# A change to a kernel

A Trainium2 kernel in raw Bass. Each change is traced through the code before it is run; then its result is given, and at the end why.

## The inputs

From the reference program:

~~~python
kernel_name = 'mk_decoder_preln_d2_seqx_r4_c434d9'
~~~

The reference program's inputs, by name, type and shape:

~~~text
x: float32 [4, 512, 512]
ctx_512: float32 [4, 512, 128]
L0_attn_Wq_down: float32 [512, 256]
L0_attn_Wq_up: float32 [256, 512]
L0_attn_Wkv_down: float32 [512, 357]
L0_attn_Wkv_up: float32 [341, 768]
L0_attn_Wo: float32 [512, 512]
L0_attn_gq: float32 [256]
L0_attn_gkv: float32 [341]
L0_ffn_norm_w: float32 [512]
L0_ffn_gate_w: float32 [32, 512]
L0_ffn_w13: float32 [32, 512, 512]
L0_ffn_w2: float32 [32, 256, 512]
L0_ffn_shared_gate_w: float32 [512, 256]
L0_ffn_shared_up_w: float32 [512, 256]
L0_ffn_shared_down_w: float32 [256, 512]
L1_attn_W_Q: float32 [16, 512, 128]
L1_attn_W_K: float32 [16, 512, 128]
L1_attn_W_V: float32 [16, 512, 128]
L1_attn_W_O: float32 [16, 128, 512]
L1_attn_b_Q: float32 [16, 128]
L1_attn_b_K: float32 [16, 128]
L1_attn_b_V: float32 [16, 128]
L1_attn_b_O: float32 [512]
L1_xattn_W: float32 [1, 256]
L1_xattn_b: float32 [1]
L1_ffn_w_gate: float32 [2048, 512]
L1_ffn_w_up: float32 [2048, 512]
L1_ffn_w_down: float32 [512, 2048]
~~~

## The kernel

This version passes the check below. Parts that the changes do not touch are left out, as marked.

~~~python
from contextlib import ExitStack
import numpy as np
import concourse.bass as bass
from concourse import mybir
from concourse.alu_op_type import AluOpType as ALU
ACT = mybir.ActivationFunctionType
F32 = mybir.dt.float32
FR = mybir.dt.float32r
BF16 = mybir.dt.bfloat16
F16 = mybir.dt.float16
U32 = mybir.dt.uint32
AX = mybir.AxisListType
B, S, D = 4, 512, 512
# ... lines 14 to 22 left out
        self.nc, self.of = nc, {}
# ... lines 24 to 33 left out
        self.of = {}
class Own:
    def __init__(self, sem):
        self.sem, self.n = sem, 0
    def inc(self, inst):
        inst.then_inc(self.sem, 1)
        self.n += 1
        return self.n
def stage_end(nc, G, S, last=False):
    G.stage += 1
    for e in (nc.tensor, nc.scalar, nc.vector, nc.gpsimd):
        e.drain().then_inc(G.arrived, 1)
    sp = nc.sync
    sp.wait_ge(G.arrived, 4 * G.stage)
    if last:
        return
    S.clear(sp)
    sp.drain().then_inc(G.go, 1)
    for e in (nc.tensor, nc.scalar, nc.vector, nc.gpsimd, sp):
        e.wait_ge(G.go, G.stage)
def ln_stats_dve(e, S, dv, G, tiles, eps=1e-5):
    t0, t1 = tiles[0], tiles[-1] + 1
    for i in tiles:
        t = dv.inc(e.bn_stats(G.st[:, i, :], G.X[:, i, :]))
    for i in tiles:
        e.wait_ge(dv.sem, t)
        u = dv.inc(e.bn_aggr(G.mv[:, i, :], G.st[:, i, :]))
    e.wait_ge(dv.sem, u)
    e.tensor_scalar(G.ve[:, t0:t1], G.mv[:, t0:t1, 1:2].rearrange("p a b -> p (a b)"), eps, None, ALU.add).then_inc(S["ln_var"], 1)
def ln_rstd_pool(e, S, G, tiles, n):
    t0, t1 = tiles[0], tiles[-1] + 1
    e.wait_ge(S["ln_var"], n)
    e.tensor_tensor(G.rs[:, t0:t1], G.ve[:, t0:t1], G.nhalf[:, 0:t1 - t0], ALU.pow).then_inc(S["ln_rstd"], 1)
def ln_apply(e, G, i, dst):
    return e.tensor_scalar(dst, G.X[:, i, :], G.mv[:, i, 0:1], G.rs[:, i:i + 1], ALU.subtract, ALU.mult)
def four(v):
    return v.rearrange("p (k n) -> p k n", k=4)
class LatentOrder:
# ... lines 72 to 78 stand in the diff
                self.fill[s, p] = self.place(s, p)
                if p == 0 and 0 <= s < self.N:
                    order.append(("row", s))
                order += self.fill[s, p]
        self.index = {u: k for k, u in enumerate(order)}
# ... lines 84 to 91 stand in the diff
        return [("w", b - 1, y) for y in range(4)] if 0 < b < B - 1 else []
    def place(self, s, p):
        b, r = divmod(s, 4)
        if s == -1:
            v = self.project(0)["v"]
            return [v[2]] if p == 0 else [v[3]] if p == 2 else []
        if s == self.N:
# ... lines 99 to 112 stand in the diff
        if kind == "row":
            return "a_rows", n[0] + 1
        if kind in ("kr", "ssn", "ivq", "ivk"):
            return {"kr": "a_krp", "ssn": "a_ssv", "ivq": "a_ivq", "ivk": "a_ivk"}[kind], n[0] + 1
        if kind == "kv":
            return ("a_kv", 2 * n[0] + n[1] + 1) if n[1] < 2 else ("a_kr", n[0] + 1)
        if kind in ("cq", "qa", "qb", "qs", "kn"):
            return {"cq": "a_cq", "qa": "a_qa", "qb": "a_qb", "qs": "a_qs", "kn": "a_kn"}[kind], 2 * n[0] + n[1] + 1
        return {"x": "a_xT", "v": "a_V", "w": "a_X"}[kind], 4 * n[0] + n[1] + 1
LATENT = LatentOrder()
A_SCALE = float(1 / np.sqrt(np.float32(32)))
def latent_memory(sb):
    M = Mem()
    M.rope = sb("a_rope", [128, 2690])
    M.wqd, M.wkd = sb("a_wqd", [128, 4, 256]), sb("a_wkd", [128, 4, 384])
    M.wq, M.wqs = sb("a_wq", [128, 2, 512]), sb("a_wqs", [128, 2, 256])
    M.wkn, M.wv, M.wo = sb("a_wkn", [128, 3, 256]), sb("a_wv", [128, 3, 512]), sb("a_wo", [128, 4, 512])
    M.gq, M.gk = sb("a_gq", [128, 2]), sb("a_gk", [128, 3])
    M.xn, M.xT = sb("a_xn", [128, 2, 512]), sb("a_xT", [128, 4, 512])
    M.cq, M.sq = sb("a_cq", [128, 2, 512]), sb("a_sq", [128, 2, 512])
    M.kv, M.sk = sb("a_kv", [128, 3, 512]), sb("a_sk", [128, 3, 512])
    M.ssv, M.iv = sb("a_ssv", [128, 8]), sb("a_iv", [128, 2, 8])
    M.dgq, M.dgk = sb("a_dgq", [128, 4, 128]), sb("a_dgk", [128, 4, 128])
    M.cosi, M.sini, M.ivk = sb("a_cosi", [128, 2, 512]), sb("a_sini", [128, 2, 512]), sb("a_ivk", [128, 2, 512])
    M.qs, M.kr = sb("a_qs", [128, 2, 512]), sb("a_kr", [128, 2, 512])
    M.QT, M.KT = sb("a_QT", [128, 4, 512]), sb("a_KT", [128, 4, 512])
    M.V = sb("a_V", [128, 2, 4, 512])
    M.P, M.acc = sb("a_P", [128, 2, 4, 512]), sb("a_acc", [128, 4, 384])
    M.mx, M.r1, M.m3 = sb("a_mx", [128, 4, 4]), sb("a_r1", [128, 4, 4]), sb("a_m3", [128, 4, 4, 32], BF16)
    M.mr = sb("a_mr", [128, 2, 512], BF16)
    M.rec, M.o = sb("a_rec", [128, 512]), sb("a_o", [128, 4, 512])
    return M
def latent_sp(e, S, a, M, G):
    x = [a["x"][b].rearrange("(t p) d -> p t d", p=128) for b in range(B)]
    e.dma_start(G.X[:, 0, :], x[0][:, 0, :]).then_inc(S["x0_0"], 16)
    e.dma_start(G.cst[:, :], a["cst"]).then_inc(S["cst"], 16)
# ... lines 149 to 157 left out
    for n, w in (("wkn", M.wkn), ("wv", M.wv)):
        e.dma_start(w[:, 0:2, :], a[n][0:256, :].rearrange("(k p) n -> p k n", p=128)).then_inc(S["a_wk"], 16)
        e.dma_start(w[0:85, 2, :], a[n][256:341, :]).then_inc(S["a_wk"], 16)
# ... lines 161 to 164 left out
def latent_pe(e, S, M, G):
    ps, O = G.ps, LATENT
    def spare(use):
# ... lines 168 to 172 left out
        kind = use[0]
# ... lines 174 to 188 left out
        elif kind == "cq":
# ... lines 190 to 195 left out
        elif kind == "kv":
# ... lines 197 to 199 left out
                t = e.matmul(bank, M.wkd[:, k, m * 128:m * 128 + 128], M.xT[:, k, :], start=k == 0, stop=k == 3)
            t.then_inc(S["a_kvp"], 1)
        elif kind == "kr":
            e.wait_ge(S["a_kr"], b + 1)
            e.matmul(bank, M.rope[96:128, 2560:2688], M.kv[96:128, 2, :], start=True, stop=True).then_inc(S["a_krm"], 1)
        elif kind == "ssn":
            e.wait_ge(S["a_sum2"], b + 1)
            for t_i in range(4):
                e.matmul(bank[:, t_i:t_i + 1], M.sq[:, 0, t_i * 128:t_i * 128 + 128], G.ones[:, 0:1], start=True, stop=True)
                t = e.matmul(bank[:, 4 + t_i:5 + t_i], M.sk[:, 0, t_i * 128:t_i * 128 + 128], G.ones[:, 0:1], start=True, stop=True)
            t.then_inc(S["a_ssn"], 1)
        elif kind == "ivq":
            e.wait_ge(S["a_dgq"], b + 1)
            e.matmul(bank, G.ones, M.dgq[:, :, :].rearrange("p t n -> p (t n)"), start=True, stop=True).then_inc(S["a_ivqp"], 1)
        elif kind == "ivk":
            e.wait_ge(S["a_dgk"], b + 1)
            e.matmul(bank, G.ones, M.dgk[:, :, :].rearrange("p t n -> p (t n)"), start=True, stop=True).then_inc(S["a_ivkp"], 1)
        elif kind in ("qa", "qs", "qb"):
            t_i = use[2]
            w, c = {"qa": (M.wq, 2 * t_i), "qb": (M.wq, 2 * t_i + 1), "qs": (M.wqs, t_i)}[kind]
            e.wait_ge(S["a_cq"], 2 * b + 2)
            e.wait_ge(S["a_wq"], 32)
            for k in range(2):
                t = e.matmul(bank, w[:, k, c * 128:c * 128 + 128], M.cq[:, k, :], start=k == 0, stop=k == 1)
            t.then_inc(S["a_" + kind + "p"], 1)
        elif kind == "kn":
            t_i = use[2]
            e.wait_ge(S["a_kv2"], b + 1)
            e.wait_ge(S["a_kv"], 2 * b + 2)
            e.wait_ge(S["a_wk"], 64)
            for k in range(3):
                w = 128 if k < 2 else 85
                t = e.matmul(bank, M.wkn[0:w, k, t_i * 128:t_i * 128 + 128], M.kv[0:w, k, :], start=k == 0, stop=k == 2)
            t.then_inc(S["a_knp"], 1)
        elif kind == "v":
# ... lines 235 to 240 stand in the diff
            t.then_inc(S["a_vp"], 1)
        else:
            y = use[2]
            e.wait_ge(S["a_o"], 4 * b + 4)
            e.wait_ge(S["a_wout"], 16)
            for k in range(4):
                t = e.matmul(bank, M.o[:, k, y * 128:y * 128 + 128], M.wo[:, k, :], start=k == 0, stop=k == 3)
            t.then_inc(S["a_wp"], 1)
    def scores(g, j):
        b, c = divmod(g, 4)
        if j == 0:
            e.wait_ge(S["a_QT"], g + 1)
            e.wait_ge(S["a_KT"], g + 1)
        if g and j == 0:
            if g >= 2:
                e.wait_ge(S["a_ex"], 3 * (g - 1))
            else:
                e.wait_ge(S["a_mx"], 3)
        elif g:
            e.wait_ge(S["a_ex"], 3 * (g - 1) + j)
        elif j:
            e.wait_ge(S["a_mx"], j)
        for q, c0 in (((3, 0),), ((2, 0), (0, 384)), ((1, 0),))[j]:
            w = 128 * (q + 1)
            for i in range(4):
                e.matmul(ps[:, i, c0:c0 + w], M.QT[32 * i:32 * i + 32, c, q * 128:q * 128 + 128], M.KT[32 * i:32 * i + 32, c, 0:w], start=True, stop=False)
            for i in range(4):
                t = e.matmul(ps[:, i, c0 + w - 128:c0 + w], G.identb, G.maskb, start=False, stop=True)
        t.then_inc(S["a_S"], 1)
    def turned(g, j):
        b, c = divmod(g, 4)
        if j == 0:
            e.wait_ge(S["a_rows"], g + 1)
        if g + 1 < O.N:
            e.wait_ge(S["a_mx"], 3 * (g + 1) + j + 1)
# ... lines 276 to 310 left out
    for use in O.first:
        spare(use)
    e.wait_ge(S["cb"], 1)
    for s in range(-1, O.N + 1):
        for p in range(6):
            j = p // 2
            if p % 2 == 0:
                if s + 1 < O.N:
                    scores(s + 1, j)
                if p == 0 and 0 <= s < O.N:
                    spare(("row", s))
# ... lines 322 to 329 left out
            for use in O.fill[s, p]:
                spare(use)
# ... lines 332 to 335 left out
        elif y == 2:
            e.wait_ge(S["a_ex"], 3 * O.N)
        if y == 0:
            e.wait_ge(S["a_o"], O.N - 1)
        for k in range(3):
            e.matmul(ps[:, (6, 7, 0, 1)[y], :], M.xT[:, k, y * 128:y * 128 + 128], M.wo[:, k, :], start=k == 0, stop=False)
    e.wait_ge(S["a_o"], O.N)
    for y in range(4):
        e.matmul(ps[:, (6, 7, 0, 1)[y], :], M.xT[:, 3, y * 128:y * 128 + 128], M.wo[:, 3, :], start=False, stop=True).then_inc(S["a_wp"], 1)
def latent_act(e, S, M, G):
    ps, O = G.ps, LATENT
    def spare(use):
        bank = ps[:, 6 + O.index[use] % 2, :]
        kind = use[0]
        if kind == "row":
            g = use[1]
            e.wait_ge(S["a_rowp"], g + 1)
            if g >= 2:
                e.wait_ge(S["a_T"], 3 * (g - 1))
            e.activation(M.mr[:, g % 2, :], bank.bitcast(BF16)[:, 0:512], ACT.Copy).then_inc(S["a_rows"], 1)
            return
        b = use[1]
        if kind == "x":
            t_i = use[2]
            e.wait_ge(S["a_xTp"], 4 * b + t_i + 1)
            if b:
                e.wait_ge(S["a_kvp"], 3 * b)
            e.activation(M.xT[:, :, t_i * 128:t_i * 128 + 128], four(bank), ACT.Copy).then_inc(S["a_xT"], 1)
        elif kind == "cq":
            m = use[2]
            e.wait_ge(S["a_cqp"], 2 * b + m + 1)
            e.wait_ge(S["a_g"], 32)
            if b:
                e.wait_ge(S["a_qbp"], 2 * b)
                e.wait_ge(S["a_ssn"], b)
            e.activation(M.sq[:, m, :], bank, ACT.Square)
# ... lines 372 to 378 stand in the diff
                e.wait_ge(S["a_ssn"], b)
            if m < 2:
                e.activation(M.sk[:, m, :], bank, ACT.Square)
                e.activation(M.kv[:, m, :], bank, ACT.Copy, scale=M.gk[:, m:m + 1]).then_inc(S["a_kv"], 1)
            else:
                e.activation(M.sk[0:85, 2, :], bank[0:85, :], ACT.Square)
                e.activation(M.kv[0:85, 2, :], bank[0:85, :], ACT.Copy, scale=M.gk[0:85, 2:3]).then_inc(S["a_kv2"], 1)
        elif kind == "kr":
            e.wait_ge(S["a_krm"], b + 1)
            if b:
                e.wait_ge(S["a_KT"], 4 * b)
            else:
                e.wait_ge(S["a_rope"], 16)
            e.activation(M.kr[:, 0, :], bank, ACT.Copy, scale=M.rope[:, 2688:2689])
            e.activation(M.kr[:, 1, :], bank, ACT.Copy, scale=M.rope[:, 2689:2690]).then_inc(S["a_krp"], 1)
        elif kind == "ivk":
            e.wait_ge(S["a_ivkp"], b + 1)
            if b:
                e.wait_ge(S["a_kn"], 2 * b)
            e.activation(M.ivk[:, 0, :], bank, ACT.Copy, scale=M.rope[:, 2689:2690])
            e.activation(M.ivk[:, 1, :], bank, ACT.Copy, scale=M.rope[:, 2688:2689]).then_inc(S["a_ivk"], 1)
        elif kind == "v":
            t_i = use[2]
            e.wait_ge(S["a_vp"], 4 * b + t_i + 1)
            e.wait_ge(S["a_iv"], b + 1)
            if b >= 2:
                e.wait_ge(S["a_pv"], 12 * (b - 1))
            e.activation(M.V[:, b % 2, t_i, :], bank, ACT.Copy, scale=M.iv[:, b % 2, 4 + t_i:5 + t_i]).then_inc(S["a_V"], 1)
    def exps(g, j):
        n = 3 * g + j
        e.wait_ge(S["a_T"], n + 1)
        if n >= 2:
            e.wait_ge(S["a_pv"], n - 1)
            e.wait_ge(S["a_acc"], 2 * g + 1 if j == 2 else 2 * g - 1 if j == 0 else 2 * g)
        w = (512, 512, 256)[j]
        e.activation(M.P[:, n % 2, :, 0:w], ps[:, 0:4, 0:w], ACT.Exp, scale=A_SCALE).then_inc(S["a_ex"], 1)
    for use in O.first:
        spare(use)
    for s in range(-1, O.N + 1):
        for p in range(6):
            if p == 0 and 0 <= s < O.N:
                spare(("row", s))
            if p % 2 == 1 and 0 <= s < O.N:
                exps(s, p // 2)
            for use in O.fill[s, p]:
                spare(use)
def latent_dve(e, S, M, G):
    ps, O, dv = G.ps, LATENT, Own(S["dve"])
# ... lines 427 to 439 left out
    def spare(use):
        bank = ps[:, 6 + O.index[use] % 2, :]
        kind, b = use[0:2]
        if kind == "x" and b == 0:
            norm(0, use[2])
        elif kind == "kv" and use[2] == 2:
            e.wait_ge(S["a_kv2"], b + 1)
# ... lines 447 to 450 left out
            e.tensor_tensor(M.kv[96:128, 2, :], bank[96:128, :], turn[96:128, :], ALU.mult).then_inc(S["a_kr"], 1)
# ... lines 452 to 466 left out
        elif kind == "qs":
# ... lines 468 to 472 left out
            e.tensor_tensor(M.qs[:, 0, :], bank, M.sini[:, 0, :], ALU.mult)
            e.tensor_tensor(M.qs[:, 1, :], bank, M.sini[:, 1, :], ALU.mult).then_inc(S["a_qs"], 1)
        elif kind in ("qa", "qb"):
            n, c = 2 * b + use[2], 2 * use[2] + (kind == "qb")
# ... lines 477 to 480 left out
        elif kind == "kn":
# ... lines 482 to 514 left out
        e.tensor_tensor(M.m3[:, :, :, 2], M.r1[:, :, :], M.m3[:, :, :, 1], ALU.subtract).then_inc(S["a_m3"], 1)
        peak.last = t
    def first_sums(g):
        e.wait_ge(S["a_pv"], 3 * g + 1)
        e.reciprocal(M.rec[:, 0:128], ps[:, 5, 0:128]).then_inc(S["a_rec0"], 1)
    def settle(g):
        b, c = divmod(g, 4)
        e.wait_ge(S["a_sum"], g + 1)
        t = dv.inc(e.reciprocal(M.rec[:, 128:512], ps[:, 5, 128:512]))
        e.wait_ge(S["a_pv"], 3 * g + 3)
        if 0 < b < B - 1 and c == 0:
            e.wait_ge(S["a_wp"], 4 * b)
        e.wait_ge(dv.sem, t)
        e.wait_ge(S["a_rec0"], g + 1)
        e.tensor_tensor((M.o if b + 1 < B else M.xT)[:, c, :], ps[:, 4, :], M.rec[:, :], ALU.mult).then_inc(S["a_o"], 1)
    e.memset(G.nhalf[:, :], -0.5).then_inc(S["nhalf"], 1)
    for t_i in range(2):
        first_stats(t_i)
    for use in O.first:
        spare(use)
        if use in (("x", 0, 0), ("x", 0, 1)):
            first_stats(use[2] + 2)
        if use == ("x", 0, 3):
            e.wait_ge(S["cst"], 16)
            for j, c in enumerate((C_ID, C_MASK, C_U, C_ONE)):
                t = e.tensor_copy(G.cb[:, j, :], G.cst[:, c:c + 128])
            t.then_inc(S["cb"], 1)
    for s in range(-1, O.N + 1):
        for p in range(6):
            if p % 2 == 0 and s + 1 < O.N:
                peak(s + 1, p // 2)
            for use in O.fill[s, p]:
                spare(use)
            if p == 1 and s >= 1:
                settle(s - 1)
            if p == 4 and 0 <= s < O.N:
# ... lines 551 to 559 stand in the diff
                    norm(b, 2)
                    norm(b, 3)
    for y in range(4):
        i = 4 * (B - 1) + y
        e.wait_ge(S["a_wp"], i + 1)
        e.tensor_tensor(G.X[:, i, :], ps[:, (6, 7, 0, 1)[y], :], G.X[:, i, :], ALU.add).then_inc(S["a_X"], 1)
def latent_pool(e, S, M, G):
# ... lines 567 to 580 stand in the diff
                e.wait_ge(S["a_V"], 4 * (b - 1))
            e.tensor_tensor(M.iv[:, b % 2, :], M.ssv[:, :], G.nhalf[:, 0:8], ALU.pow).then_inc(S["a_iv"], 1)
            e.wait_ge(S["a_iv"], b + 1)
            for n, (dg, done, read) in enumerate(((M.dgq, "a_dgq", "a_ivqp"), (M.dgk, "a_dgk", "a_ivkp"))):
                if b:
                    e.wait_ge(S[read], b)
                e.tensor_tensor(dg[:, :, :], G.ident.unsqueeze(1).broadcast_to([128, 4, 128]),
                                M.iv[:, b % 2, 4 * n:4 * n + 4].unsqueeze(2).broadcast_to([128, 4, 128]), ALU.mult).then_inc(S[done], 1)
        elif kind in ("qa", "qb"):
            n, c = 2 * b + use[2], 2 * use[2] + (kind == "qb")
            e.wait_ge(S["a_" + kind], n + 1)
            e.tensor_tensor(M.QT[:, c, :], M.QT[:, c, :], M.qs[:, c % 2, :], ALU.add).then_inc(S["a_QT"], 1)
        elif kind == "kn":
            n, c = 2 * b + use[2], 2 * use[2]
            e.wait_ge(S["a_kn"], n + 1)
            e.wait_ge(S["a_krp"], b + 1)
            e.tensor_tensor(M.KT[:, c, :], M.KT[:, c, :], M.kr[:, 0, :], ALU.add).then_inc(S["a_KT"], 1)
            e.tensor_tensor(M.KT[:, c + 1, :], M.KT[:, c + 1, :], M.kr[:, 1, :], ALU.add).then_inc(S["a_KT"], 1)
    def gather(g, j):
        n = 3 * g + j
        e.wait_ge(S["a_ex"], n + 1)
        if j == 1:
            if g:
                e.wait_ge(S["a_sum"], g)
            t = po.inc(e.tensor_tensor(M.acc[:, :, :], M.P[:, (n - 1) % 2, :, 128:512], M.P[:, n % 2, :, 0:384], ALU.add))
            e.wait_ge(po.sem, t)
            e.tensor_tensor(M.acc[:, :, 256:384], M.acc[:, :, 256:384], M.P[:, n % 2, :, 384:512], ALU.add).then_inc(S["a_acc"], 1)
        else:
            e.wait_ge(S["a_acc"], 2 * g + 1)
            e.tensor_tensor(M.acc[:, :, 128:384], M.acc[:, :, 128:384], M.P[:, n % 2, :, 0:256], ALU.add).then_inc(S["a_acc"], 1)
    e.memset(M.m3[:, :, :, :], 0.0).then_inc(S["a_m30"], 1)
    e.wait_ge(S["nhalf"], 1)
    for t_i in range(4):
        ln_rstd_pool(e, S, G, range(t_i, t_i + 1), t_i + 1)
    e.wait_ge(S["cst"], 16)
    for use in O.first:
        spare(use)
    for s in range(-1, O.N + 1):
        b = s // 4 + 1
        for p in range(6):
            if p in (3, 5) and 0 <= s < O.N:
# ... lines 622 to 628 stand in the diff
    DEEP = 6
    SCORES = (0, 1, 2)
    RING = (3, 4, 5, 6)
    def __init__(self):
        self.work = [(b, g) for b in range(B) for g in range(8)]
        self.N = len(self.work)
        self.at, self.order = {}, []
        for n in range(-1, self.N + 4):
            for s in range(8):
                self.at[n, s] = self.step(n, s)
                self.order += [u for u in self.at[n, s] if u not in self.FIRST]
                v = 8 * n + s - self.LAG
                if 0 <= v < 8 * self.N:
                    self.order += [("ex", v, 0), ("ex", v, 1)]
        self.index = {u: k for k, u in enumerate(self.order)}
    FIRST = [("keys", 0, t, h) for t in range(4) for h in range(2)][0:4]
    def step(self, n, s):
        if n < 0:
            return [("keys", 0, t, h) for t in range(4) for h in range(2)] + [("one", 0)] if s == 0 else []
        out = []
        if n < self.N:
            b, g = self.work[n]
            if b + 1 < B and 2 <= g <= 5 and s in (0, 7):
                out.append(("keys", b + 1, g - 2, s // 7))
            if s == 1:
                out.append(("one", 2 * n + 1))
            if s == 5 and n + 1 < self.N:
                out.append(("one", 2 * n + 2))
            if s == 7:
                out.append(("top", 2 * n))
        if s == 4 and 1 <= n <= self.N:
            out.append(("top", 2 * n - 1))
        if s == 3 and 0 <= n - 3 < self.N:
            out.append(("settle", n - 3))
        return out
    def bank(self, use):
        if use in self.FIRST:
# ... lines 666 to 671 left out
        kind, r = use[0:2]
# ... lines 673 to 677 left out
CROSS = CrossOrder()
def cross_memory(sb):
    M = Mem()
    M.xn = sb("b_xn", [128, 2, 4, 512])
    M.QG = sb("b_QG", [128, 3, 4, 4, 64])
    M.Q = sb("b_Q", [128, CROSS.DEEP, 512], FR)
    M.C = sb("b_C", [128, 2, 4, 128])
    M.KS = sb("b_KS", [128, 2, 8, 2, 64])
    M.KT, M.V = sb("b_KT", [128, 2, 8, 512], FR), sb("b_V", [128, 2, 4, 8, 32])
    M.PT = sb("b_PT", [128, 2, 2, 4, 512])
    M.mx, M.nr, M.top = sb("b_mx", [128, 2, 4, 2]), sb("b_nr", [128, 2, 128]), sb("b_tops", [128, 4, 128], FR)
    M.rv, M.tmp = sb("b_rv", [128, 2, 4, 4]), sb("b_tmp", [128, 2, 4, 4, 16])
    M.OT = sb("b_OT", [128, 2, 512])
# ... lines 691 to 723 left out
def cross_pe(e, S, M, G):
    ps, O = G.ps, CROSS
# ... lines 726 to 731 left out
    def spare(use):
        bank = ps[:, O.bank(use), :] if use in O.FIRST else room(use)
        kind = use[0]
# ... lines 735 to 790 left out
    for n in range(-1, O.N + 4):
        for s in range(8):
            t = 8 * n + s
            v = t - O.LAG
            for use in O.at[n, s]:
                spare(use)
# ... lines 797 to 806 left out
def cross_act(e, S, M, G):
    ps, O = G.ps, CROSS
    def spare(use):
        kind, bank = use[0], ps[:, O.bank(use), :]
# ... lines 811 to 827 left out
    for use in O.at[-1, 0]:
        spare(use)
    for n in range(O.N + 4):
        j = n - 3
        for s in range(8):
            for use in O.at[n, s]:
                spare(use)
# ... lines 835 to 848 left out
    ps, O, dv = G.ps, CROSS, Own(S["dve"])
# ... lines 850 to 901 left out
def cross_pool(e, S, M, G):
    O, po = CROSS, Own(S["pool"])
    e.memset(M.KS[:, :, :, :, 48:64], 0.0)
    t = po.inc(e.memset(M.V[:, :, :, :, 16:32], 0.0))
    e.wait_ge(po.sem, t)
# ... lines 907 to 910 left out
    po.inc(e.memset(M.nr[:, :, :], 0.0))
# ... lines 912 to 917 left out
    def gather(n):
        b, g = O.work[n]
        part = M.QG[:, n % 3, :, :, :]
# ... lines 921 to 925 left out
        t = po.inc(e.tensor_copy(part[:, :, :, 0:16].bitcast(FR), src))
        e.wait_ge(po.sem, t)
        e.tensor_tensor(part[:, :, :, 16:32], src, part[:, :, :, 0:16], ALU.subtract)
        e.tensor_copy(part[:, :, :, 32:48], part[:, :, :, 0:16]).then_inc(S["b_QG"], 1)
    def parts(r):
# ... lines 931 to 935 left out
        t = po.inc(e.tensor_scalar(cols[:, 0, :, :].bitcast(FR), src, -1.0, None, ALU.mult))
        e.wait_ge(po.sem, t)
# ... lines 938 to 942 left out
    for n in range(O.N + 4):
        if n < O.N:
# ... lines 945 to 948 left out
            if b + 1 < B:
# ... lines 950 to 952 left out
                if 1 <= g <= 4:
                    cross_keys(e, S, po, M, b + 1, g - 1)
# ... lines 955 to 982 left out
def expert_weights_memory(sb, DW):
# ... lines 984 to 987 left out
    W.wh, W.wl, first = flat_w(DW.wh[:, :, :, :]), flat_w(DW.wl[:, :, :, :]), flat_w(DW.w[:, :, :, :])
    W.raw = (first, W.wr[:, 0, :, :], W.wr[:, 1, :, :])
# ... lines 990 to 1000 left out
def route_memory(sb, W):
    M = Mem()
    M.h = W.wr[:, :, 0:4, :]
    M.rt = sb("c_rt", [128, R_N])
    M.m4, M.ck, M.rk, M.pl = sb("c_m4", [128, 32, 4], BF16), sb("c_ck", [128, 3]), sb("c_rk", [128, 3]), sb("c_pl", [128, 6])
    M.sel, M.dj = sb("c_sel", [128, 96]), sb("c_dj", [128, 128])
    M.jt, M.jd, M.step = sb("c_jt", [128, 32, 4]), sb("c_jd", [128, 32, 3]), sb("c_step", [128, NT, 32])
    M.pq, M.cq = sb("c_pq", [128, 2, 16], F16), sb("c_cq", [128, 2, 16], F16)
    M.fl = sb("c_fl", [128, 16])
    M.ip, M.ic = sb("c_ip", [128, 128], F16), sb("c_ic", [128, 128], F16)
    hot = W.Xe[:, :, :].rearrange("p k n -> p (k n)").bitcast(F16).rearrange("p (z j k n) -> p z j k n", z=2, j=4, k=4)
    M.oc, M.op, M.ot = (hot[:, :, j, :, :] for j in range(3))
    M.y, M.hT = sb("c_y", [128, 4, 512]), sb("c_hT", [128, B, 4, 512])
    M.nw, M.gw = sb("c_nw", [128, 512]), sb("c_gw", [128, 4, 32])
    M.wg, M.wu, M.wd = W.wg, W.wu, W.wd
    M.ss, M.iv, M.ab = sb("c_ss", [128, NT]), sb("c_iv", [128, NT]), sb("c_ab", [128, NT, 2])
    M.sg, M.ag = sb("c_sg", [128, 2, 512]), sb("c_ag", [128, 2, 512])
    M.lg, M.es, M.sc = sb("c_lg", [128, 4, 4]), sb("c_es", [128, 4, 32]), sb("c_sc", [128, 4, 32])
    M.m8, M.i8 = sb("c_m8", [128, 4, 8]), sb("c_i8", [128, 4, 8], U32)
    M.idf, M.oh, M.o2 = sb("c_idf", [128, 16]), sb("c_oh", [128, B, 16, 32]), sb("c_o2", [128, 16, 32])
    M.mk, M.mkb = sb("c_mk", [128, 4, 32]), sb("c_mkb", [128, 4, 32], BF16)
    M.ms = sb("c_ms", [128, NT + 1, 32], BF16)
    M.pg, M.pb, M.pc = sb("c_pg", [128, B, 4, 32]), sb("c_pb", [128, B, 4, 32]), sb("c_pc", [128, 4, 32])
    M.fi = sb("c_fi", [128, 2, 16])
    M.tf = sb("c_tf", [128, 128])
    return M
def shared_order(n):
    up, down = lambda b, f: ("up", b, f), lambda b: [("down", b, t) for t in range(4)]
    return ([up(0, 0)], [up(0, 1)], down(0) + [up(1, 0)], [up(1, 1)],
            down(1) + [up(2, 0), up(2, 1)] + down(2))[n]
# ... lines 1031 to 1045 left out
def route_pe(e, S, M, W, G):
    ps = G.ps
    def shared(part):
        kind, b, t_i = part
        if kind == "up":
# ... lines 1051 to 1075 left out
    for b in range(B):
# ... lines 1077 to 1096 left out
        for part in shared_order(b):
            shared(part)
# ... lines 1099 to 1108 left out
    for part in shared_order(B):
        shared(part)
        if part == ("down", 1, 0):
            slots(B - 1, range(0, 2))
        if part == ("down", 1, 1):
# ... lines 1114 to 1118 left out
        if part == ("down", 1, 3):
# ... lines 1120 to 1122 left out
        if part == ("up", 2, 0):
# ... lines 1124 to 1126 left out
def route_act(e, S, M, W, G):
    ps = G.ps
    def shared(part):
        kind, b, f = part
        if kind == "up":
# ... lines 1132 to 1147 left out
    for b in range(B):
# ... lines 1149 to 1156 left out
        for part in shared_order(b):
            shared(part)
    tokens(B - 1)
    for part in shared_order(B):
        shared(part)
# ... lines 1162 to 1164 left out
def route_dve(e, S, M, W, G):
# ... lines 1166 to 1210 left out
        of = lambda v: v.unsqueeze(1).broadcast_to([128, NT, 32])
# ... lines 1212 to 1221 left out
    def norms(b):
# ... lines 1223 to 1232 left out
        e.tensor_scalar(M.iv[:, ts], M.ss[:, ts], 1e-6, None, ALU.add).then_inc(S["c_iv"], 1)
# ... lines 1234 to 1302 left out
    def place(b):
# ... lines 1304 to 1317 left out
        e.tensor_scalar(M.cq[:, b % 2, :], M.fl[:, :], TO_128, 1.0 / 128, ALU.subtract, ALU.mult)
# ... lines 1319 to 1321 left out
    def hot(b, t_i):
        i = 4 * b + t_i
        z, ks = i % 2, slice(4 * t_i, 4 * t_i + 4)
        of = lambda v: v.unsqueeze(1).broadcast_to([128, 4, 128])
# ... lines 1326 to 1330 left out
        e.tensor_tensor(M.oc[:, z, :, :], of(M.ic[:, :]), at(M.cq), ALU.is_equal).then_inc(S["c_oc"], 1)
# ... lines 1332 to 1338 left out
    def shared(part):
        kind, b, f = part
        if kind == "up":
# ... lines 1342 to 1357 left out
    for b in range(B):
# ... lines 1359 to 1363 left out
        for part in shared_order(b):
            if part[0] == "down":
                shared(part)
# ... lines 1367 to 1369 left out
        for part in shared_order(b):
            if part[0] == "up":
                shared(part)
        place(b)
    counted()
    for part in shared_order(B):
        shared(part)
        if part == ("down", 1, 1):
            ranked()
            gathered(B - 1)
        if part == ("down", 1, 3):
            weights_found()
            slots()
        if part == ("up", 2, 0):
# ... lines 1384 to 1387 left out
def route_pool(e, S, a, M, W, G, hscr):
    def rstd(b):
        ln_rstd_pool(e, S, G, range(4 * b, 4 * b + 4), 1)
    def inverse(b):
        e.wait_ge(S["c_iv"], b + 1)
        e.tensor_tensor(M.ss[:, 4 * b:4 * b + 4], M.iv[:, 4 * b:4 * b + 4], G.nhalf[:, 0:4], ALU.pow).then_inc(S["c_inv"], 1)
# ... lines 1394 to 1411 left out
    M = Mem()
    wh, wl = sb("x_wh", [128, 2, 6, 512], FR), sb("x_wl", [128, 2, 6, 512], FR)
    M.wh, M.wl = (W.wh, wh[:, 0, :, :], wh[:, 1, :, :]), (W.wl, wl[:, 0, :, :], wl[:, 1, :, :])
    M.XH, M.XL = sb("x_XH", [128, 2, 4, 128], FR), sb("x_XL", [128, 2, 4, 128], FR)
    M.gh, M.gl = sb("x_gh", [128, 2, 256], FR), sb("x_gl", [128, 2, 256], FR)
    M.sg, M.ag, M.eo = sb("x_sg", [128, 2, 256]), sb("x_ag", [128, 2, 256]), sb("x_eo", [128, 4, 512])
    M.gf, M.mk, M.pr, M.sm = sb("x_gf", [128, LATE, 4]), sb("x_mk", [128, 4, LATE, 4]), sb("x_pr", [128, 7, LATE, 4]), sb("x_sm", [128, 3, LATE])
    M.early = [sb("x_er", [128, 4, 512])[:, :, :], W.wr[:, 0, 0:4, :], W.wr[:, 1, 0:4, :]]
    M.last = [wh[:, 0, r, :].bitcast(F32) for r in range(6)]
# ... lines 1421 to 1447 left out
def expert_pe(e, S, M, W, G):
# ... lines 1449 to 1456 left out
    def up(j):
# ... lines 1458 to 1465 left out
    def down(j):
        u = unit_of(j)
        z, y = u % 3, j % 2
        e.wait_ge(S["x_gl"], j + 1)
        if u:
            e.wait_ge(S["x_wl"], split_pieces(3 * u + 2))
        if j >= 2:
            e.wait_ge(S["x_eo"], j - 1)
        mm3(e, ps[:, 4 + y, :], [(M.gh[:, y, 128 * k:128 * k + 128], M.gl[:, y, 128 * k:128 * k + 128], M.wh[z][:, 4 + k, :], M.wl[z][:, 4 + k, :]) for k in range(2)]).then_inc(S["x_dn"], 1)
# ... lines 1475 to 1499 left out
    for j in range(NTILE + 2):
        if j < NTILE:
            up(j)
        if 0 <= j - 1 < NTILE:
            turn_act(j - 1)
        if j >= 2:
            down(j - 2)
# ... lines 1507 to 1569 left out
def expert_dve(e, S, M, W, DW, G):
    ps, dv = G.ps, Own(S["dve"])
    def late_rows():
# ... lines 1573 to 1575 left out
        for c, first in enumerate((90, 92, 93)):
            t = dv.inc(e.tensor_scalar(M.mk[:, 1 + c, :, :], M.gf[:, :, :], 128.0 * first - 0.5, 1.0, ALU.is_gt, ALU.mult))
# ... lines 1578 to 1701 left out
ZCH = ((0, 0, 512), (512, 128, 384), (1152, 256, 256), (896, 256, 256))
# ... lines 1703 to 1705 left out
class DenseOrder:
# ... lines 1707 to 1719 left out
    def pieces(self, i, first):
        n = 2 * (i - first)
# ... lines 1722 to 1769 left out
DENSE = DenseOrder()
# ... lines 1771 to 1790 left out
    M = Mem()
    M.xh, M.xl = sb("d_xh", [128, 4, 1024], FR), sb("d_xl", [128, 4, 1024], FR)
    M.wh, M.wl = W.wh, W.wl
    M.woh, M.wol = sb("d_woh", [128, 2, 512], FR), sb("d_wol", [128, 2, 512], FR)
    M.qk = sb("d_qk", [128, 2, 4, 512], FR)
    M.Vh, M.Vl = sb("d_Vh", [128, 2, 4, 256], FR), sb("d_Vl", [128, 2, 4, 256], FR)
    M.P, M.PTh, M.PTl = sb("d_P", [128, 2, 1280]), sb("d_PTh", [128, 1408], FR), sb("d_PTl", [128, 1408], FR)
    M.zh, M.zl = sb("d_zh", [128, 2, 512], FR), sb("d_zl", [128, 2, 512], FR)
    M.xn, M.cmb = sb("d_xn", [128, 2, 512]), sb("d_cmb", [128, 2, 4, 512])
    M.mk, M.nb = sb("d_mk", [128, 512]), sb("d_nb", [128, 2, 4])
    M.sm, M.rv = sb("d_sm", [128, 2, 4]), sb("d_rv", [128, 2, 4])
    M.wj, M.wi, M.bb, M.si = sb("d_wj", [128, 128]), sb("d_wi", [128, 2]), sb("d_bb", [128, 1]), sb("d_si", [128, 8])
    M.ab, M.ws = sb("d_ab", [128, 8, 2]), sb("d_ws", [128, 3, 8])
    free = M.cmb[:, :, :, :].rearrange("p a k n -> p (a k n)")
    M.piece = [free[:, 1024 * r:1024 * r + 1024] for r in range(3)]
    M.cT = free[:, 3072:4096].rearrange("p (b n) -> p b n", b=2)
    M.tern = [free[:, 3072 + 512 * r:3584 + 512 * r].bitcast(BF16) for r in range(2)]
    M.row, M.sg = M.xn[:, 0, :], M.xn[:, 1, :]
# ... lines 1809 to 1870 left out
def dense_pe(e, S, M, G):
    ps, O = G.ps, DENSE
# ... lines 1873 to 1883 left out
    def project(kind, i):
        c, u = O.index[kind, i], i // 2
        ws, x0 = u // 2, 512 * (u % 2)
        out = ps[:, 4 + c % 2, :]
        e.wait_ge(S["d_xl"], 2 if (kind, i) == ("v", 0) else 4 * O.batch(u) + 4)
        if ws:
            e.wait_ge(S["d_wl"], 3 * ws - 2 + "qkv".index(kind))
        if c >= 2:
            e.wait_ge(S["d_pl"], c - 1)
        if kind == "v":
            for y in range(2):
                c0 = x0 + (2 * (i % 2) + y) * 128
                t = mm3(e, out[:, y * 256:y * 256 + 256], [(M.xh[:, k, c0:c0 + 128], M.xl[:, k, c0:c0 + 128], M.wh[:, 2, k, :], M.wl[:, 2, k, :]) for k in range(4)])
        else:
            j, cs = "qkv".index(kind), slice(i % 2 * 128, i % 2 * 128 + 128)
            t = mm3(e, out, [(M.wh[:, j, k, cs], M.wl[:, j, k, cs], M.xh[:, k, x0:x0 + 512], M.xl[:, k, x0:x0 + 512]) for k in range(4)])
        t.then_inc(S["d_pp"], 1)
    def scores(i, q):
# ... lines 1902 to 1907 left out
        qs = slice(q * 128, q * 128 + 128)
        out = ps[:, q % 2, :]
        e.matmul(out[:, 0:n], M.qk[:, y, 0, qs], M.qk[:, y, 2, 0:n], start=True, stop=False)
        e.matmul(out[:, 0:n], M.qk[:, y, 0, qs], M.qk[:, y, 3, 0:n], start=False, stop=False)
        e.matmul(out[:, 0:n], M.qk[:, y, 1, qs], M.qk[:, y, 2, 0:n], start=False, stop=True).then_inc(S["d_sc"], 1)
# ... lines 1913 to 1937 left out
    def values(p, slot):
# ... lines 1939 to 1944 left out
        for k in range(4):
            e.wait_ge(S["d_tl"], 3 * p + min(k, 2) + 1)
            c0, q0, n = ZCH[k]
            vs = slice(h * 128, h * 128 + 128)
            out, vh, vl = ps[:, 6, q0:q0 + n], M.Vh[:, u % 2, k, vs], M.Vl[:, u % 2, k, vs]
# ... lines 1950 to 1969 left out
    project("v", 0)
    turn_x(2)
    turn_x(3)
    project("q", 0)
    project("k", 0)
    e.wait_ge(S["d_zero"], 2)
    for i in range(NI + 2):
        for s in O.steps(i):
            if s[0] == "s":
                scores(i, s[1])
            elif s[0] == "p":
                project(s[1], s[2])
# ... lines 1982 to 1991 left out
def dense_act(e, S, M, W, G):
    ps, O = G.ps, DENSE
# ... lines 1994 to 2007 left out
    def project(kind, i):
        c = O.index[kind, i]
        src = ps[:, 4 + c % 2, :]
        e.wait_ge(S["d_pp"], c + 1)
        if kind == "v":
            u = i // 2
            t = e.activation(M.Vh[:, u % 2, 2 * (i % 2):2 * (i % 2) + 2, :], src.rearrange("p (t n) -> p t n", t=2), ACT.Copy)
        else:
            bias, j = ((W.bq, 0), (W.bk, 2))["qk".index(kind)]
            h = 2 * (i // 4 % 8) + i % 2
            if i == 0:
                e.wait_ge(G.dense_bias, 64)
            t = e.activation(M.qk[:, i % 2, j, :], src, ACT.Identity, bias=bias[:, h:h + 1])
        t.then_inc(S["d_ph"], 1)
# ... lines 2022 to 2056 left out
        e.activation(M.sg, M.row, ACT.Tanh, bias=M.si[:, t:t + 1], scale=0.5).then_inc(S["d_sg"], 1)
# ... lines 2058 to 2063 left out
    project("v", 0)
    turn_x(3)
    split_o(0)
    project("q", 0)
    project("k", 0)
    for i in range(NI + 2):
        if i % 4 == 2 and 6 <= i < NI:
            split_o((i - 2) // 4)
        for s in O.steps(i):
            if s[0] == "s":
                soft(i, s[1])
            elif s[0] == "p":
                project(s[1], s[2])
# ... lines 2077 to 2099 left out
def dense_dve(e, S, M, W, G):
    ps, O, dv = G.ps, DENSE, Own(S["dve"])
# ... lines 2102 to 2131 left out
    def project(kind, i):
        c = O.index[kind, i]
        src = ps[:, 4 + c % 2, :]
        e.wait_ge(S["d_ph"], c + 1)
        if kind == "v":
            u = i // 2
            vs = slice(2 * (i % 2), 2 * (i % 2) + 2)
            t = e.tensor_tensor(M.Vl[:, u % 2, vs, :], src.rearrange("p (t n) -> p t n", t=2), M.Vh[:, u % 2, vs, :].bitcast(F32), ALU.subtract)
        else:
            bias, j = ((W.bq, 0), (W.bk, 2))["qk".index(kind)]
            h = 2 * (i // 4 % 8) + i % 2
            if i == 0:
                e.wait_ge(G.dense_bias, 64)
            t = e.scalar_tensor_tensor(out=M.qk[:, i % 2, j + 1, :], in0=src, scalar=bias[:, h:h + 1], in1=M.qk[:, i % 2, j, :].bitcast(F32), op0=ALU.add, op1=ALU.subtract)
        t.then_inc(S["d_pl"], 1)
# ... lines 2147 to 2231 left out
    project("v", 0)
# ... lines 2233 to 2235 left out
    project("q", 0)
    combine(5)
    project("k", 0)
    split_first()
    for i in range(NI + 2):
        for s in O.steps(i):
            if s[0] == "s":
                peak(i, s[1])
            elif s[0] == "p":
                project(s[1], s[2])
# ... lines 2246 to 2300 left out
def dense_pool(e, S, M, W, G, eoscr):
    O, po = DENSE, Own(S["pool"])
# ... lines 2303 to 2319 left out
    def weigh(b):
# ... lines 2321 to 2324 left out
        t = po.inc(e.tensor_scalar(c, r, -0.4, None, ALU.mult))
        e.tensor_scalar(f, r, 0.4, 1.0, ALU.mult, ALU.add)
        e.wait_ge(po.sem, t)
        t = po.inc(e.tensor_tensor(c, c, m, ALU.mult))
        e.wait_ge(po.sem, t)
# ... lines 2330 to 2412 left out
        elif k in (3, 4, 6, 7) and 1 <= n < NT:
# ... lines 2414 to 2422 left out
        kind, i = use[0:2]
        if kind in ("in", "d", "lean"):
# ... lines 2425 to 2430 left out
    M = Mem()
    M.wb = [sb(f"f_w{j}", [128, 4, 2048], BF16) for j in range(3)]
    M.cT, M.wj, M.wi, M.bb = sb("e_cT", [128, 2, 512]), sb("e_wj", [128, 128]), sb("e_wi", [128, 2]), sb("e_bb", [128, 1])
    M.si, M.sg, M.xm = sb("e_si", [128, 8]), sb("e_sg", [128, 2, 512]), sb("e_xm", [128, 2, 512])
    M.sj = sb("e_sj", [128, 2, 512])
    M.ab = sb("e_ab", [128, 8, 2])
    M.had2, M.nid = sb("f_had2", [128, 2, 256], FR), sb("f_nid", [128, 128], FR)
    M.xn, M.tx = sb("f_xn", [128, 512]), sb("f_tx", [128, 512])
# ... lines 2439 to 2461 left out
def tail_pe(e, S, M, G):
# ... lines 2463 to 2473 left out
    def spare(use):
# ... lines 2475 to 2485 left out
        elif kind == "d":
            down(bank, i)
# ... lines 2488 to 2499 left out
        elif kind == "h":
            g = use[2]
            e.wait_ge(S["f_itT"], 4 * i + 3 + g // 2)
            for k in range(2):
                for w in range(2):
                    j = 2 * g + k + 8 * w
                    for x, part in enumerate((M.ih, M.il)):
                        t = e.matmul(bank[:, k * 256:k * 256 + 256], part[:, (4 * i + j // 4) % 6, j % 4, :], M.had2[:, w, :], start=(w, x) == (0, 0), stop=(w, x) == (1, 1))
# ... lines 2508 to 2531 left out
    def down(bank, i):
        e.wait_ge(S["f_qiT"], 2 * i + (1 if i == NT - 1 else 2))
        if i == 0:
            e.wait_ge(S["f_w2"], 16)
        for k in range(16):
            if k == 8 and i == NT - 1:
                e.wait_ge(S["f_qiT"], 2 * i + 2)
            t = e.matmul(bank, M.qiT[:, i % 2, k, :], wd[:, k, :], start=k == 0, stop=k == 15)
        t.then_inc(S["f_dn"], 1)
    spare(("in", 0))
    for n in range(NT + 3):
        for k in range(8):
# ... lines 2544 to 2547 left out
            for use in O.uses[n, k]:
                spare(use)
def tail_act(e, S, M, G):
# ... lines 2551 to 2570 left out
    def spare(use):
# ... lines 2572 to 2614 left out
    spare(("in", 0))
    small(1)
    for n in range(NT + 3):
        for k in range(8):
# ... lines 2619 to 2624 left out
            for use in O.uses[n, k]:
                spare(use)
# ... lines 2627 to 2632 left out
def tail_dve(e, S, M, G):
# ... lines 2634 to 2692 left out
    def down(i):
        e.wait_ge(S["f_s3"], i + 1)
        e.wait_ge(S["f_dn"], i + 1)
        e.scalar_tensor_tensor(out=G.X[:, i, :], in0=ps[:, O.bank(("d", i)), :], scalar=M.sc[:, i, 3:4], in1=G.X[:, i, :], op0=ALU.mult, op1=ALU.add).then_inc(S["f_X"], 1)
# ... lines 2697 to 2705 left out
    for n in range(NT + 3):
        for k in range(8):
# ... lines 2708 to 2731 left out
            if k == 7:
                if n + 2 < NT:
                    whole(n + 2)
                if 0 <= n - 3 < NT:
                    down(n - 3)
# ... lines 2737 to 2740 left out
def tail_pool(e, S, M, G):
    po = Own(S["pool"])
    def mix(b):
# ... lines 2744 to 2747 left out
        t = po.inc(e.tensor_scalar(c, r, -0.4, None, ALU.mult))
        e.tensor_scalar(a, r, 0.4, 1.0, ALU.mult, ALU.add)
        e.wait_ge(po.sem, t)
        t = po.inc(e.tensor_tensor(c, c, m, ALU.mult))
        e.wait_ge(po.sem, t)
        e.tensor_scalar(c, c, 0.3, None, ALU.add).then_inc(S["e_ab"], 1)
    def rstd(i):
        m, v, r, c = G.mv[:, i, 0:1], G.ve[:, i:i + 1], G.rs[:, i:i + 1], M.nm[:, i:i + 1]
        if i >= 2:
            e.wait_ge(S["f_var"], i - 1)
            t = po.inc(e.tensor_scalar(v, G.mv[:, i, 1:2], 1e-5, None, ALU.add))
            e.wait_ge(po.sem, t)
            po.inc(e.tensor_tensor(r, v, G.nhalf[:, 0:1], ALU.pow))
        t = po.inc(e.tensor_scalar(c, m, -1.0, None, ALU.mult))
        e.wait_ge(po.sem, t)
# ... lines 2763 to 2904 left out
def kernel(**inputs):
# ... lines 2906 to 2917 left out
    up = np.asarray(inputs["L0_attn_Wq_up"]).reshape(256, 2, 2, 4, 32)
    nope, rope = up[..., 0:16], up[..., 16:32]
# ... lines 2920 to 2922 left out
    up = np.asarray(inputs["L0_attn_Wkv_up"]).reshape(341, 2, 2, 4, 48)
    host["wkn"] = np.ascontiguousarray(np.concatenate([up[:, :, 1, :, 0:16], up[:, :, 0, :, 0:16]], axis=-1).reshape(341, 256))
    host["wv"] = np.ascontiguousarray(up[..., 16:48].reshape(341, 512))
    down = np.asarray(inputs["L0_attn_Wkv_down"])
    host["wkd"] = np.ascontiguousarray(np.concatenate([down[:, 0:341], np.zeros((512, 11), np.float32), down[:, 341:357], down[:, 341:357][:, swap]], axis=1))
# ... lines 2928 to 2945 left out
~~~

## The check

Each version is built for the chip and then run in the instruction-level simulator with its race detector on. The run must end, and the outputs must be finite and agree with the reference within bounds. A version can fail by a data race, a semaphore race, a deadlock, NaN or inf, wrong values, a read of memory that it has not written, or a refusal by the build. The simulator fills memory that was never written with NaN and refuses most reads of bytes that still belong to an earlier tile.

## Change 1, to the kernel above

~~~diff
--- before.py
+++ after.py
@@ -72,7 +72,7 @@
     def __init__(self):
         self.N = 4 * B
         first = self.project(0)
-        self.first = first["x"] + first["c"] + first["k"] + first["iv"] + first["q0"] + first["v"][0:2]
+        self.first = first["x"] + first["c"] + first["k"] + first["iv"][0:2] + first["v"][0:1] + first["iv"][2:4] + first["q0"] + first["v"][1:2]
         self.fill, order = {}, list(self.first)
         for s in range(-1, self.N + 1):
             for p in range(6):
@@ -84,8 +84,8 @@
         self.order = order
     @staticmethod
     def project(b):
-        up = lambda t: [("kn", b, t), ("qs", b, t), ("qa", b, t), ("qb", b, t)]
-        return {"x": [("x", b, t) for t in range(4)], "c": [("cq", b, m) for m in range(2)], "k": [("kv", b, m) for m in range(3)],
+        up = lambda t: [("qs", b, t), ("kn", b, t), ("qa", b, t), ("qb", b, t)]
+        return {"x": [("x", b, t) for t in range(4)], "c": [("cq", b, m) for m in range(2)], "k": [("kv", b, m) for m in (2, 0, 1)],
                 "iv": [("kr", b), ("ssn", b), ("ivq", b), ("ivk", b)], "q0": up(0), "q1": up(1), "v": [("v", b, t) for t in range(4)]}
     @staticmethod
     def down(b):
@@ -99,14 +99,15 @@
             return []
         if r == 0:
             q1, w = self.project(b)["q1"], self.down(b)
-            return (q1[0:1], q1[1:2], q1[2:4], w[0:1], w[1:2], w[2:3])[p]
+            x = self.project(b + 1)["x"][0:1] if b + 1 < B else []
+            return (q1[0:1], q1[1:2], q1[2:4], w[0:1], w[1:3], w[3:4] + x)[p]
         if b + 1 == B:
             return {(1, 0): [("w", b - 1, 0)], (1, 2): [("w", b - 1, 1)], (2, 0): [("w", b - 1, 2)], (2, 2): [("w", b - 1, 3)]}.get((r, p), [])
         n = self.project(b + 1)
         if r == 1:
-            return (self.down(b)[3:4] + n["x"][0:2], n["x"][2:4] + n["c"][0:1], n["c"][1:2], n["k"][0:1], n["k"][1:2], [])[p]
+            return (n["x"][1:3], n["x"][3:4] + n["c"][0:1], n["c"][1:2] + n["k"][0:1], n["k"][1:3], n["iv"][0:1], [])[p]
         if r == 2:
-            return (n["k"][2:3] + n["iv"][0:1], n["iv"][1:2], n["iv"][2:4] + n["q0"][0:1], n["q0"][1:3], n["q0"][3:4], [])[p]
+            return (n["iv"][1:2], [], n["iv"][2:3], n["iv"][3:4] + n["q0"][0:1], n["q0"][1:3], n["q0"][3:4])[p]
         return (n["v"][0:1], n["v"][1:2], n["v"][2:3], [], n["v"][3:4], [])[p]
     def release(self, use):
         kind, n = use[0], use[1:]
@@ -235,6 +236,8 @@
             t_i = use[2]
             e.wait_ge(S["a_kv2"], b + 1)
             e.wait_ge(S["a_kv"], 2 * b + 2)
+            if b == 0:
+                e.wait_ge(S["a_wk"], 64)
             for k in range(3):
                 w = 128 if k < 2 else 85
                 t = e.matmul(bank, M.kv[0:w, k, t_i * 128:t_i * 128 + 128], M.wv[0:w, k, :], start=k == 0, stop=k == 2)
@@ -372,7 +375,7 @@
             e.activation(M.cq[:, m, :], bank, ACT.Copy, scale=M.gq[:, m:m + 1]).then_inc(S["a_cq"], 1)
         elif kind == "kv":
             m = use[2]
-            e.wait_ge(S["a_kvp"], 3 * b + m + 1)
+            e.wait_ge(S["a_kvp"], 3 * b + (m + 1) % 3 + 1)
             if b:
                 e.wait_ge(S["a_knp"], 2 * b)
                 e.wait_ge(S["a_vp"], 4 * b)
@@ -551,9 +554,9 @@
                 first_sums(s)
             b = s // 4 + 1
             if 0 <= s and b < B:
-                if s % 4 == 0 and p == 3:
+                if s % 4 == 0 and p == 2:
                     stats(b)
-                if s % 4 == 0 and p == 5:
+                if s % 4 == 0 and p == 4:
                     norm(b, 0)
                     norm(b, 1)
                 if s % 4 == 1 and p == 0:
@@ -567,14 +570,17 @@
     O, po = LATENT, Own(S["pool"])
     def spare(use):
         kind, b = use[0:2]
-        if kind == "kr":
+        if kind == "cq" and use[2] == 1:
             e.wait_ge(S["a_cq"], 2 * b + 2)
             e.tensor_tensor(M.sq[:, 0, :], M.sq[:, 0, :], M.sq[:, 1, :], ALU.add)
+        elif kind == "kv" and use[2] == 0:
+            e.wait_ge(S["a_kv2"], b + 1)
+            e.wait_ge(S["a_kv"], 2 * b + 1)
+            spare.part = po.inc(e.tensor_tensor(M.sk[0:85, 0, :], M.sk[0:85, 0, :], M.sk[0:85, 2, :], ALU.add))
+        elif kind == "kv" and use[2] == 1:
             e.wait_ge(S["a_kv"], 2 * b + 2)
-            t = po.inc(e.tensor_tensor(M.sk[:, 0, :], M.sk[:, 0, :], M.sk[:, 1, :], ALU.add))
-            e.wait_ge(S["a_kv2"], b + 1)
-            e.wait_ge(po.sem, t)
-            e.tensor_tensor(M.sk[0:85, 0, :], M.sk[0:85, 0, :], M.sk[0:85, 2, :], ALU.add).then_inc(S["a_sum2"], 1)
+            e.wait_ge(po.sem, spare.part)
+            e.tensor_tensor(M.sk[:, 0, :], M.sk[:, 0, :], M.sk[:, 1, :], ALU.add).then_inc(S["a_sum2"], 1)
         elif kind == "ssn":
             e.wait_ge(S["a_ssv"], b + 1)
             if b >= 2:
@@ -622,7 +628,7 @@
                 gather(s, p // 2)
             for use in O.fill[s, p]:
                 spare(use)
-            if 0 <= s < O.N and b < B and s % 4 == 0 and p == 3:
+            if 0 <= s < O.N and b < B and s % 4 == 0 and p == 2:
                 ln_rstd_pool(e, S, G, range(4 * b, 4 * b + 4), b + 4)
 class CrossOrder:
     LAG = 14
~~~

### Trace

1. Hunks in order.
- `self.first`: v0 moves between ssn and ivq, and iv precedes q0.
- `project`: `qs` goes before `kn`; kv order becomes 2, 0, 1.
- `place`: r=0, 1 and 2 fills are redistributed. This touches PSUM banks 6 and 7 through `O.index[use] % 2`.
- PE `v`: adds `a_wk` 64 for b == 0.
- ACT `kv`: new `a_kvp` count.
- DVE: `stats` at p 2, `norm(b,0)` and `norm(b,1)` at p 4.
- Pool: the sq sum moves to cq1, and the sk sums to kv0 and kv1 (`a_sum2`, `po.sem`).
- Pool: `ln_rstd_pool` at p 2.

2. Is each use still placed exactly once? `first` holds x 4, c 2, k 3, kr, ssn, v0, ivq, ivk, four q0, v1: 19, as before. For a later batch: x0 at (0,5); x1, x2 at (1,0); x3, cq0 at (1,1); cq1, kv2 at (1,2); kv0, kv1 at (1,3); kr at (1,4); ssn at (2,1); ivq (2,2); ivk, qs0 (2,3); kn0, qa0 (2,4); qb0 (2,5). The w slices are 0:1, 1:3 and 3:4, so four. At b=3 x is `[]` and `down(3)` is empty, so the explicit w table serves. The total is unchanged, and with it the parity of the last uses ahead of the final banks 6 and 7.

3. Bank numbers in `first`: kv2 6, kv0 7, kv1 8, kr 9, ssn 10, v0 11, ivq 12, ivk 13, qs0 14, kn0 15. The release of kv2 is `a_kr` b+1, whose DVE line reads `bank[96:128, :]` after `e.wait_ge(S["a_kv2"], b + 1)`, so both readers are behind it. The release of kv0 is `a_kv` 2b+1 and of kv1 2b+2; ACT still handles m=0 before m=1, so those counts name the right reads.

4. Does ACT wait for the right matmul? PE increments `a_kvp` in order 2, 0, 1. `3 * b + (m + 1) % 3 + 1` gives 3b+1 for m=2, 3b+2 for m=0, 3b+3 for m=1. For b=0: 1, 2, 3; for b=3: 10, 11, 12. Exact match. The x guard `a_kvp` 3b still means all kv matmuls of the previous batch.

5. Weights for v0: could v0 read `M.wv` before its DMA, since kn used to come first? There are four increments of 16 on `a_wk`, total 64, and the new `e.wait_ge(S["a_wk"], 64)` demands all of them. The Trainium skill's DMA page says only the full count proves landing; this is the full count. Later batches follow on the same PE queue.

6. ACT v0 waits `a_iv` 1 before scaling. Pool raises it in its ssn spare after `a_ssv` 1, from DVE ssn, from PE ssn, which precedes v0 on PE. ivq then waits only for ssn's bank and dgq. No cycle. Columns 4..7 of `M.iv` are written by that same pow.

7. Pool sums. cq1: `a_cq` 2b+2, and each Square precedes its Copy on ACT, which the PSUM page of the Trainium skill calls a strict FIFO queue. kv0: `a_kv2` b+1 and `a_kv` 2b+1 cover slices 2 and 0. kv1: `a_kv` 2b+2 and `po.sem` at `spare.part`. Is `spare.part` fresh? kv0 and kv1 are adjacent in `first` and both in (1,3), so no gather changes it and the value is this batch's. Since partitions map to fixed cores and the wait is present, the partial sum is finished. Partitions 85..127 of slice 0 receive only slice 1, as intended.

8. Does `a_sum2` cover the sq add, which carries no increment? It is issued earlier on Pool, and every core does its share of it before its share of the last sk add, whose completion needs all eight cores (GPSIMD page). The old code relied on the same order. Overwriting: ACT cq and kv for batch b wait `a_ssn` b, which follows `a_sum2` b. Closed.

9. kr at (1,4): DVE kv2 work is at (1,2), so `a_kr` arrives. ACT waits `a_KT` 4b; the previous batch's kn1 sits at (0,1). PE ssn at (2,1) needs `a_sum2` from Pool (1,3). Pool makes dgq and dgk at (2,1); PE ivq reads at (2,2).

10. qs before kn: they write different tensors. DVE's qs now directly follows its ivq in `first` and, at any distance, reads the `sini` that ivq writes, which needs a wait or an explicit drain between them; its wait lines are left out, and five lines stand there. No printed line makes qs depend on kn.

11. Scores deadlines. `scores(4b+4, 0)` is issued at r=3, p=0 and needs `a_QT` 4b+5 (qa0 at (2,4)) and `a_KT` 4b+5 (kn0 at (2,4)). `scores(4b+5)` needs qb0 at (2,5), issued one s later. `scores(4b+6)` needs qa1 at (0,2) and kn1 at (0,1), issued at r=1. Overwriting: kn0 writes KT[0:2] at (2,4), while scores 4b+1 were issued at r=0; kn1 writes KT[2:4] after scores 4b+3, issued at r=2. Later than before for kn0.

12. x0 at (0,5): PE needs `norm(b,0)`, now DVE p 4 after `first_sums(s)`, which waits `a_pv` 3s+1. Could PE sit at x0 while `pv(s,0)` is unissued? `exps(s,0)` is ACT p 1 and scores(s+1,1) at PE p 2 already needs it. The PE pv lines (among 322-329) precede the fill; where pv(s,0) sits is not printed, but nothing printed puts it after the p 5 fill.
norm depends on `ln_rstd_pool` at Pool p 2, fed by `stats` at DVE p 2; neither needs a later PE step. n = b+4 is unchanged.

13. x1, x2 at (1,0): DVE `norm(b,2)` and `norm(b,3)` come at s%4 == 1, p 0, after `peak(s+1,0)`, whose scores PE issues before the fill. norm 3 reuses slot 1 after x1, which PE issues before x2; x3 is at (1,1). No loop. ACT's row needs PE's row, also earlier.

14. w uses: w(b-1,0) at (0,3) needs `a_o` 4b, given by `settle(4b-1)` at DVE (0,1). `settle(4b)` at s=4b+1, p 1 waits `a_wp` 4b; w3 is now at (0,5), earlier than before. row(4b+1) waits w3's `a_X`, from the DVE fill (0,5). All forward.

15. The riskiest new access is v0's early matmul from `M.wv`, closed by the added `a_wk` 64; next is the split sk sum, closed by `spare.part`. The renumbered `a_kvp` counts match on first, middle and last batches. What remains open includes hidden waits in DVE qs and the pv placement. The forecast is that the version passes.

Verdict before the run: it passes the check (chance of passing: 86 in 100).

### Result

The version passed the check. It also gave the right result on a Trainium2 chip.

## Why change 1 passed

A near version failed with a data race:

~~~text
RaceCondition: Single-core race (core 0)
READ(a_wv) without proper synchronization with prior op WRITE(a_wv) that updates a_wk to 48, but this READ only waited on a_wk >= 0. The prior op is SDMA packets on HWDGE queue of SP (qSPDynamicHW) engines 0,1,2,3,4,5,6,7,8,9,10,11,12,13,14,15 (#14 on engine 0).
Prior Instruction I-63 :  SP DMACopy out=[dt.float32@a_wv_set:[[1536, 128], [512, 2], [1, 512]]] in=[dt.float32@in_wv_set:[[512, 128], [65536, 2], [1, 512]]] queue=qSPDynamicHW mode=Copy oob_is_err=True cce_op=AluOpType.bypass single_packet=False ant_dge_precooked=True  update:S[a_wk]+=16
[cut]
~~~

From that version to this one:

~~~diff
--- before.py
+++ after.py
@@ -237,4 +237,6 @@
             e.wait_ge(S["a_kv2"], b + 1)
             e.wait_ge(S["a_kv"], 2 * b + 2)
+            if b == 0:
+                e.wait_ge(S["a_wk"], 64)
             for k in range(3):
                 w = 128 if k < 2 else 85
~~~

The place most easily broken is the first batch's early value projection. Before the change `self.first` ran `first["q0"]` ahead of `first["v"][0:2]`. The `kn` use in `q0` executed `e.wait_ge(S["a_wk"], 64)` on the PE queue, so every later read of `M.wv` inherited that wait. Now `first["v"][0:1]` stands at index 11 and `kn` at 15, so v0 is the first PE user of the `a_wk` weights.

SP loads `wkn` and `wv` in two pieces each, four increments of 16: 16 and 32 for `wkn`, 48 and 64 for `wv`. The near version differs only by lacking `if b == 0:` and its `e.wait_ge(S["a_wk"], 64)` in the `v` branch. Its message names the `a_wv` write that brings `a_wk` to 48 and a read that waited for `a_wk >= 0`. The reading instruction is cut off, so it is likely v0's matmul. The second `wv` piece, to 64, was equally unordered.

The rule comes from the code's counts and the Trainium skill's DMA page: only the full completion count shows that the data landed. The wait for 64 covers all four pieces. Batches after the first follow it on the same PE queue.

The trace in hindsight. The forecast was right. Step 5 decided it: it saw that `kn` used to come first, counted four increments of 16, and closed the read with the added wait. Step 15 named that access as the riskiest. Steps 2 and 9 misplace one use: the tuple for r=2 begins with `n["iv"][1:2]`, so ssn, and with it Pool's `dgq` and `dgk`, stand at (2,0), not (2,1); the slot at (2,1) is empty. They still come before ivq at (2,2), so the conclusion holds. Step 3 calls 6 to 15 bank numbers, but they are positions in the order, and the bank is 6 plus the position modulo 2. Steps 10, 12 and 13 leaned on left-out lines: the waits in DVE's `qs` branch, the placement of the PE value matmuls, and the slot guard in `norm`. The simulator pass settles that none of them produced a race or deadlock there. The right result on a chip agrees with it for the runs made.

To carry over. When a use is moved ahead of another on the same engine, check which DMA waits it had inherited from the one it overtakes, and that it now waits for the full count of every piece it reads.
